# A change to a kernel

A Trainium2 kernel in Tile for eight cores. Each change is traced through the code before it is run; then its result is given, and at the end why.

## The inputs

From the reference program:

~~~python
kernel_name = 'mk_macaron_d1_jaxref_r8_393d83'
_drawn_inputs = setup_float32
def setup_float32(seed: int=0):
    np.random.seed(seed)
    _w = jnp.asarray
    def _L0_attn_setup():
        import math
        import jax, jax.numpy as jnp
        import numpy as np
        BATCH, LENGTH, D_MODEL, D_STATE = (8, 256, 128, 64)
        DT_MIN, DT_MAX = (0.001, 0.1)
        key = jax.random.key(0)
        k1, k2, k3, k4 = jax.random.split(key, 4)
        x = jax.random.normal(k1, (BATCH, LENGTH, D_MODEL), dtype=jnp.float32)
        log_dt = jax.random.uniform(k2, (D_MODEL,), dtype=jnp.float32) * (math.log(DT_MAX) - math.log(DT_MIN)) + math.log(DT_MIN)
        scale = 1.0 / math.sqrt(D_STATE)
        B = jax.random.normal(k3, (D_MODEL, D_STATE), dtype=jnp.float32) * scale
        C = jax.random.normal(k4, (D_MODEL, D_STATE), dtype=jnp.float32) * scale
        D = jnp.ones((D_MODEL,), dtype=jnp.float32)
        return {'x': x, 'log_dt': log_dt, 'B': B, 'C': C, 'D': D}
    _L0_attn_in = _L0_attn_setup()
    def _L0_ffn_setup():
        import jax, jax.numpy as jnp
        import numpy as np
        N_EMBD = 128
        N_EXPERTS = 8
        TOP_K = 2
        B, T = (4, 256)
        key = jax.random.key(0)
        ks = jax.random.split(key, 8)
        C, E, H = (N_EMBD, N_EXPERTS, 4 * N_EMBD)
        s_in = 1.0 / np.sqrt(C)
        s_hid = 1.0 / np.sqrt(H)
        x = jax.random.normal(ks[0], (B, T, C), dtype=jnp.float32)
        W1 = jax.random.uniform(ks[1], (E, C, H), minval=-s_in, maxval=s_in, dtype=jnp.float32)
        b1 = jax.random.uniform(ks[2], (E, H), minval=-s_in, maxval=s_in, dtype=jnp.float32)
        W2 = jax.random.uniform(ks[3], (E, H, C), minval=-s_hid, maxval=s_hid, dtype=jnp.float32)
        b2 = jax.random.uniform(ks[4], (E, C), minval=-s_hid, maxval=s_hid, dtype=jnp.float32)
        Wg = jax.random.uniform(ks[5], (C, E), minval=-s_in, maxval=s_in, dtype=jnp.float32)
        bg = jax.random.uniform(ks[6], (E,), minval=-s_in, maxval=s_in, dtype=jnp.float32)
        return {'x': x, 'W1': W1, 'b1': b1, 'W2': W2, 'b2': b2, 'Wg': Wg, 'bg': bg}
    _L0_ffn_in = _L0_ffn_setup()
    _d = {'L0_attn_x': _L0_attn_in['x'], 'L0_attn_log_dt': _L0_attn_in['log_dt'], 'L0_attn_B': _L0_attn_in['B'], 'L0_attn_C': _L0_attn_in['C'], 'L0_attn_D': _L0_attn_in['D'], 'L0_ffn_W1': _L0_ffn_in['W1'], 'L0_ffn_b1': _L0_ffn_in['b1'], 'L0_ffn_W2': _L0_ffn_in['W2'], 'L0_ffn_b2': _L0_ffn_in['b2'], 'L0_ffn_Wg': _L0_ffn_in['Wg'], 'L0_ffn_bg': _L0_ffn_in['bg']}
    _x0 = _d['L0_attn_x']
    _d['L0_attn_x'] = jax.random.normal(jax.random.fold_in(jax.random.key(0), 1), (16, 256, 128), dtype=_x0.dtype)
    del _x0
    return _d
def setup_float32(seed=0):
    import zlib
    import numpy as np
    out = dict(_drawn_inputs(seed))
    spreads = {'L0_attn_D': (1.0, 0.2)}
    factors = {'L0_attn_log_dt': 64.0,
     'L0_attn_B': 64.0,
     'L0_attn_C': 64.0,
     'L0_ffn_b1': 5.063,
     'L0_ffn_b2': 4.234}
    for name, (base, spread) in spreads.items():
        noise = np.random.default_rng([zlib.crc32(name.encode()), seed]).standard_normal(out[name].shape)
        drawn = base * np.exp(spread * noise) if base else spread * noise
        out[name] = jnp.asarray(drawn.astype(out[name].dtype))
    for name, factor in factors.items():
        out[name] = (out[name] * factor).astype(out[name].dtype)
    return out
def setup_inputs():
    return {k: jnp.asarray(v).astype(jnp.bfloat16) for k, v in setup_float32(0).items()}
~~~

## The kernel

This version passes the check below.

~~~python
import numpy as np
import ml_dtypes
from concourse import mybir
from concourse.masks import make_identity
BF = mybir.dt.bfloat16
F32 = mybir.dt.float32
ACT = mybir.ActivationFunctionType
OP = mybir.AluOpType
CORES = ("core_a", "core_b", "hbm")
E, H, C, L = 8, 512, 128, 256
SHIFT = 0.25
EPS = 1e-5
def input_shard_spec():
    return {
        "L0_attn_x": (CORES, None, None),
        "L0_attn_log_dt": (CORES,),
        "L0_attn_B": (CORES, None),
        "L0_attn_C": (CORES, None),
        "L0_attn_D": (CORES,),
    }
def _tables():
    p = np.arange(128)
    m = np.arange(128)
    fw = np.zeros((128, 2, 4, 128))
    iv = np.zeros((128, 4, 2, 128))
    for i in range(2):
        t = 2 * p + i
        for q in range(4):
            f = (q % 2) * 128 + m
            ang = np.pi * ((np.outer(t, 2 * f + 1)) % 1024) / 512.0
            val = np.cos(ang) if q < 2 else -np.sin(ang)
            fw[:, i, q, :] = val
            iv[:, q, i, :] = val.T / 256.0
    return fw.astype(ml_dtypes.bfloat16), iv.astype(ml_dtypes.bfloat16)
def _ap(h):
    return h[tuple(slice(None) for _ in h.shape)]
def kernel(tc, ins, outs):
    nc = tc.nc
    x_d = _ap(ins["L0_attn_x"])
    out_d = _ap(outs[0])
    fw_np, iv_np = _tables()
    fw_d = nc.inline_tensor(fw_np, name="dft_fw")
    iv_d = nc.inline_tensor(iv_np, name="dft_iv")
    with (
        tc.sbuf_pool(name="const", bufs=1) as cp,
        tc.sbuf_pool(name="work", bufs=2) as wp,
        tc.sbuf_pool(name="hbuf", bufs=3) as hp,
        tc.psum_pool(name="ph", bufs=2) as php,
        tc.psum_pool(name="py", bufs=2) as pyp,
        tc.psum_pool(name="pm", bufs=2) as pmp,
    ):
        x_sb = cp.tile([128, 2, 2, 128], BF, name="x_sb")
        ldt = cp.tile([8, 2], BF, name="ldt")
        b_sb = cp.tile([8, 2, 64], BF, name="b_sb")
        c_sb = cp.tile([8, 2, 64], BF, name="c_sb")
        d_sb = cp.tile([1, 16], BF, name="d_sb")
        wg_sb = cp.tile([128, 8], BF, name="wg_sb")
        bg_sb = cp.tile([1, 8], BF, name="bg_sb")
        b1_sb = cp.tile([1, E, H], BF, name="b1_sb")
        b2_sb = cp.tile([8, 128], BF, name="b2_sb")
        GR = [(0, 1), (1, 2), (2, 4), (4, 8)]
        w1r = [cp.tile([128, hi - lo, H], BF, name=f"w1r{lo}") for lo, hi in GR]
        w2s = [cp.tile([128, hi - lo, 4, 128], BF, name=f"w2s{lo}") for lo, hi in GR]
        fw = cp.tile([128, 2, 4, 128], BF, name="fw")
        iv = cp.tile([128, 4, 2, 128], BF, name="iv")
        grp = {e: (g, e - lo) for g, (lo, hi) in enumerate(GR) for e in range(lo, hi)}
        w1_d = _ap(ins["L0_ffn_W1"])
        w2_d = _ap(ins["L0_ffn_W2"])
        def load_w1(eng, g):
            lo, hi = GR[g]
            eng.dma_start(out=w1r[g][:], in_=w1_d[lo:hi].rearrange("e c h -> c e h"))
        def load_w2(eng, g):
            lo, hi = GR[g]
            eng.dma_start(out=w2s[g][:], in_=w2_d[lo:hi].rearrange("e (p k) c -> p e k c", k=4))
        nc.sync.dma_start(out=x_sb[:], in_=x_d.rearrange("b (p i) c -> p b i c", i=2))
        nc.scalar.dma_start(out=b1_sb[:], in_=_ap(ins["L0_ffn_b1"])[None, :, :])
        nc.gpsimd.dma_start(out=wg_sb[:], in_=_ap(ins["L0_ffn_Wg"]))
        nc.gpsimd.dma_start(out=bg_sb[:], in_=_ap(ins["L0_ffn_bg"])[None, :])
        nc.gpsimd.dma_start(out=ldt[:], in_=_ap(ins["L0_attn_log_dt"]).rearrange("(h d) -> d h", h=2))
        nc.gpsimd.dma_start(out=b_sb[:], in_=_ap(ins["L0_attn_B"]).rearrange("(h d) n -> d h n", h=2))
        nc.gpsimd.dma_start(out=c_sb[:], in_=_ap(ins["L0_attn_C"]).rearrange("(h d) n -> d h n", h=2))
        nc.gpsimd.dma_start(out=d_sb[:], in_=_ap(ins["L0_attn_D"])[None, :])
        nc.gpsimd.dma_start(out=b2_sb[:], in_=_ap(ins["L0_ffn_b2"]))
        load_w1(nc.sync, 0)
        load_w2(nc.scalar, 0)
        load_w1(nc.sync, 1)
        load_w2(nc.scalar, 1)
        load_w1(nc.sync, 2)
        load_w2(nc.sync, 2)
        nc.sync.dma_start(out=fw[:], in_=_ap(fw_d))
        load_w1(nc.sync, 3)
        load_w2(nc.sync, 3)
        nc.sync.dma_start(out=iv[:], in_=_ap(iv_d))
        idf = cp.tile([128, 128], F32, name="idf")
        make_identity(nc, idf[:])
        idf = idf[:]
        idb = cp.tile([128, 128], BF, name="idb")
        nc.vector.tensor_copy(idb[:], idf)
        cen = cp.tile([128, 128], BF, name="cen")
        nc.vector.tensor_scalar(cen[:], idf, -1.0 / 128, None, op0=OP.add)
        posr = cp.tile([1, 128], BF, name="posr")
        nc.vector.memset(posr[:], 1.0 / (128 * SHIFT))
        negs = cp.tile([128, 128], BF, name="negs")
        nc.vector.memset(negs[:], -SHIFT)
        oner = cp.tile([1, 128], BF, name="oner")
        nc.vector.memset(oner[:], 1.0)
        nhalf = cp.tile([128, 4], F32, name="nhalf")
        nc.vector.memset(nhalf[:], -0.5)
        iota8 = cp.tile([128, 8], F32, name="iota8")
        nc.gpsimd.iota(iota8[:], pattern=[[1, 8]], base=0, channel_multiplier=0, allow_small_or_imprecise_dtypes=True)
        np1 = cp.tile([8, 2, 64], F32, name="np1")
        nc.gpsimd.iota(np1[:], pattern=[[0, 2], [1, 64]], base=1, channel_multiplier=0, allow_small_or_imprecise_dtypes=True)
        kk = cp.tile([128, 2, 128], F32, name="kk")
        nc.gpsimd.iota(kk[:], pattern=[[1, 2], [2, 128]], base=0, channel_multiplier=0, allow_small_or_imprecise_dtypes=True)
        kk_sb = kk[:].rearrange("a i p -> a (i p)")
        pg = pmp.tile([128, 8], F32, tag="m", name="pg")
        nc.tensor.matmul(pg[:], negs[:], wg_sb[:], start=True, stop=False)
        nc.tensor.matmul(pg[:], oner[:], bg_sb[:], start=False, stop=True)
        bgb = cp.tile([128, 8], F32, name="bgb")
        nc.vector.tensor_copy(bgb[:], pg[:])
        w1p = [cp.tile([128, 4, 128], BF, name=f"w1p{e}") for e in range(E)]
        def prep_w1(e):
            g, o = grp[e]
            pr = pmp.tile([128, H], F32, tag="m", name="pr")
            nc.tensor.matmul(pr[:], cen[:], w1r[g][:, o, :], start=True, stop=False)
            nc.tensor.matmul(pr[:], posr[:], b1_sb[:, e, :], start=False, stop=True)
            src = pr[:].rearrange("c (p k) -> c k p", k=4)
            if e % 2 == 0:
                nc.vector.tensor_copy(w1p[e][:], src)
            else:
                nc.scalar.copy(w1p[e][:], src)
        kh = cp.tile([128, 4, 16], BF, name="kh")
        khall = cp.tile([128, 8, 4, 16], BF, name="khall")
        ka = cp.tile([128, 4, 8, 16], BF, name="ka")
        kb = cp.tile([128, 4, 8, 16], BF, name="kb")
        def ssm_kernel():
            dt = wp.tile([8, 2], F32, name="dt")
            nc.scalar.activation(dt[:], ldt[:], ACT.Exp)
            nc.vector.tensor_scalar(dt[:], dt[:], -0.5, None, op0=OP.mult)
            z = wp.tile([8, 2, 64], F32, name="z")
            nc.vector.tensor_tensor(z[:], np1[:], dt[:].unsqueeze(2).to_broadcast([8, 2, 64]), op=OP.mult)
            ia = wp.tile([8, 128], F32, name="ia")
            nc.vector.reciprocal(ia[:], np1[:].rearrange("d h n -> d (h n)"))
            ez = wp.tile([8, 128], F32, name="ez")
            th = wp.tile([8, 128], F32, name="th")
            zf = z[:].rearrange("d h n -> d (h n)")
            nc.scalar.activation(ez[:], zf, ACT.Exp)
            nc.scalar.activation(th[:], zf, ACT.Tanh, scale=0.5)
            cb = wp.tile([8, 128], F32, name="cb")
            nc.vector.scalar_tensor_tensor(cb[:], ez[:], 1.0, th[:], op0=OP.add, op1=OP.mult)
            nc.vector.scalar_tensor_tensor(cb[:], cb[:], -2.0, ia[:], op0=OP.mult, op1=OP.mult)
            nc.vector.tensor_tensor(cb[:], cb[:], b_sb[:].rearrange("d h n -> d (h n)"), op=OP.mult)
            nc.vector.tensor_tensor(cb[:], cb[:], c_sb[:].rearrange("d h n -> d (h n)"), op=OP.mult)
            lz = wp.tile([8, 128], F32, name="lz")
            nc.vector.tensor_scalar(lz[:], zf, float(np.log(1e-10)), None, op0=OP.max)
            pt = pmp.tile([128, 16], F32, tag="m", name="pt")
            nc.tensor.transpose(pt[:, 0:8], lz[:], idf[0:8, 0:8])
            nc.tensor.transpose(pt[:, 8:16], cb[:], idf[0:8, 0:8])
            lt = wp.tile([128, 8], F32, name="lt")
            nc.vector.tensor_copy(lt[:], pt[:, 0:8])
            cbt = wp.tile([128, 8, 2], BF, name="cbt")
            nc.vector.memset(cbt[:], 0.0)
            nc.vector.tensor_copy(cbt[0:64, :, 0], pt[0:64, 8:16])
            nc.vector.tensor_copy(cbt[64:128, :, 1], pt[64:128, 8:16])
            pw = cp.tile([128, 8, 256], BF, name="pw")
            for g in range(2):
                ar = wp.tile([128, 4, 256], F32, tag="ar", name="ar")
                nc.gpsimd.tensor_tensor(ar[:], kk_sb.unsqueeze(1).to_broadcast([128, 4, 256]),
                                        lt[:, 4 * g:4 * g + 4].unsqueeze(2).to_broadcast([128, 4, 256]), op=OP.mult)
                nc.scalar.activation(pw[:, 4 * g:4 * g + 4, :], ar[:], ACT.Exp)
            pk = pmp.tile([128, 2, 2, 8], F32, tag="m", name="pk")
            for i in range(2):
                for d in range(8):
                    nc.tensor.matmul(pk[:, i, :, d], pw[:, d, 128 * i:128 * i + 128], cbt[:, d, :], start=True, stop=True)
            ks = wp.tile([128, 2, 16], BF, name="ks")
            nc.vector.tensor_copy(ks[:], pk[:].rearrange("p i h d -> p i (h d)"))
            nc.vector.tensor_tensor(ks[0:1, 0, :], pk[0:1, 0].rearrange("p h d -> p (h d)"), d_sb[:], op=OP.add)
            pf = pmp.tile([128, 4, 16], F32, tag="m", name="pf")
            for q in range(4):
                for i in range(2):
                    nc.tensor.matmul(pf[:, q, :], fw[:, i, q, :], ks[:, i, :], start=(i == 0), stop=(i == 1))
            nc.vector.tensor_copy(kh[:], pf[:])
            with tc.collective(replica_groups=[list(range(8))], shared_outs=[khall[:]], sems=1) as cc:
                (recv,) = cc.sems
                cc.remote_dma_broadcast_einops(khall[:].rearrange("p r q d -> p r (q d)"), kh[:].rearrange("p q d -> p (q d)"),
                                               remote_sem=recv, repeat="R p f -> S p R f")
                cc.wait_inc(recv, 16, acquire=[khall[:]])
            v = khall[:].rearrange("p r q d -> p q r d")
            nc.gpsimd.tensor_copy(ka[:, 0:2], v[:, 0:2])
            nc.gpsimd.tensor_copy(ka[:, 2:4], v[:, 0:2])
            nc.gpsimd.tensor_copy(kb[:, 0:2], v[:, 2:4])
            nc.gpsimd.tensor_scalar(kb[:, 2:4], v[:, 2:4], -1.0, None, op0=OP.mult)
        def layer_norm(src, tagp):
            st = wp.tile([128, 2, 6], F32, tag="st", name="st")
            mv = wp.tile([128, 2, 2], F32, tag="mv", name="mv")
            for i in range(2):
                nc.vector.bn_stats(st[:, i, :], src[:, i, :])
                nc.vector.bn_aggr(mv[:, i, :], st[:, i, :])
            ve = wp.tile([128, 2], F32, tag="ve", name="ve")
            nc.gpsimd.tensor_scalar(ve[:], mv[:, :, 1], EPS, None, op0=OP.add)
            rs = wp.tile([128, 2], F32, tag="rs", name="rs")
            nc.gpsimd.tensor_tensor(rs[:], ve[:], nhalf[:, 0:2], op=OP.pow)
            xn = wp.tile([128, 2, 128], BF, tag="xn", name="xn")
            for i in range(2):
                nc.vector.tensor_scalar(xn[:, i, :], src[:, i, :], mv[:, i, 0:1], rs[:, i:i + 1], op0=OP.subtract, op1=OP.mult)
            return xn
        def ln_gate(src):
            xn = layer_norm(src, "f")
            pt = pmp.tile([128, 256], BF, tag="m", name="ptx")
            for i in range(2):
                nc.tensor.transpose(pt[:, 128 * i:128 * i + 128], xn[:, i, :], idb[:])
            xT = wp.tile([128, 256], BF, tag="xT", name="xT")
            nc.scalar.activation(xT[:], pt[:], ACT.Copy, bias=SHIFT)
            plg = pmp.tile([128, 2, 8], F32, tag="m", name="plg")
            for i in range(2):
                nc.tensor.matmul(plg[:, i, :], xT[:, 128 * i:128 * i + 128], wg_sb[:], start=True, stop=True)
            lg = wp.tile([128, 2, 8], F32, tag="lg", name="lg")
            nc.vector.tensor_tensor(lg[:], plg[:], bgb[:].unsqueeze(1).to_broadcast([128, 2, 8]), op=OP.add)
            m8 = wp.tile([128, 2, 8], F32, tag="m8", name="m8")
            ix = wp.tile([128, 2, 8], mybir.dt.uint32, tag="ix", name="ix")
            for i in range(2):
                nc.vector.max(m8[:, i, :], lg[:, i, :])
            for i in range(2):
                nc.vector.max_index(ix[:, i, :], m8[:, i, :], lg[:, i, :])
            df = wp.tile([128, 2, 8], F32, tag="df", name="df")
            nc.vector.tensor_tensor(df[:], m8[:], m8[:, :, 0:1].to_broadcast([128, 2, 8]), op=OP.subtract)
            ex = wp.tile([128, 2, 8], F32, tag="ex", name="ex")
            nc.scalar.activation(ex[:], df[:], ACT.Exp)
            sm = wp.tile([128, 2], F32, tag="sm", name="sm")
            nc.vector.reduce_sum(sm[:], ex[:], axis=mybir.AxisListType.X)
            rc = wp.tile([128, 2], F32, tag="rc", name="rc")
            nc.vector.reciprocal(rc[:], sm[:])
            dp = wp.tile([128, 2], F32, tag="dp", name="dp")
            nc.vector.scalar_tensor_tensor(dp[:], ex[:, :, 1], -1.0, rc[:], op0=OP.add, op1=OP.mult)
            tp = wp.tile([128, 2], F32, tag="tp", name="tp")
            nc.scalar.activation(tp[:], dp[:], ACT.Tanh, scale=-0.5)
            w12 = wp.tile([128, 2, 2], F32, tag="w12", name="w12")
            nc.vector.tensor_scalar(w12[:, :, 0], tp[:], 0.25, 0.25, op0=OP.mult, op1=OP.add)
            nc.vector.tensor_scalar(w12[:, :, 1], tp[:], -0.25, 0.25, op0=OP.mult, op1=OP.add)
            eq = wp.tile([128, 2, 2, 8], F32, tag="eq", name="eq")
            nc.vector.tensor_tensor(eq[:], iota8[:].unsqueeze(1).unsqueeze(1).to_broadcast([128, 2, 2, 8]),
                                    ix[:, :, 0:2].unsqueeze(3).to_broadcast([128, 2, 2, 8]), op=OP.is_equal)
            nc.vector.tensor_tensor(eq[:], eq[:], w12[:].unsqueeze(3).to_broadcast([128, 2, 2, 8]), op=OP.mult)
            ww = wp.tile([128, 2, 8], F32, tag="ww", name="ww")
            nc.vector.tensor_tensor(ww[:], eq[:, :, 0], eq[:, :, 1], op=OP.add)
            pwT = pmp.tile([8, 256], F32, tag="m", name="pwT")
            for i in range(2):
                nc.tensor.transpose(pwT[:, 128 * i:128 * i + 128], ww[:, i, :], idf)
            wT = wp.tile([8, 256], BF, tag="wT", name="wT")
            nc.scalar.copy(wT[:], pwT[:])
            pb = pmp.tile([128, 2, 128], F32, tag="m", name="pb")
            for i in range(2):
                nc.tensor.matmul(pb[:, i, :], wT[:, 128 * i:128 * i + 128], b2_sb[:], start=True, stop=True)
            acc = wp.tile([128, 2, 128], F32, tag="acc", name="acc")
            nc.vector.tensor_tensor(acc[:], pb[:], src, op=OP.add)
            return xT, ww, acc
        def experts(state, last):
            xT, ww, acc = state
            for e in range(E):
                ph = php.tile([128, 4, 256], F32, tag="h", name="ph")
                for k in range(4):
                    nc.tensor.matmul(ph[:, k, :], w1p[e][:, k, :], xT[:], start=True, stop=True)
                h = hp.tile([128, 4, 256], BF, tag="hb", name="h")
                nc.scalar.activation(h[:], ph[:], ACT.Relu)
                py = pyp.tile([128, 2, 128], F32, tag="y", name="py")
                g, o = grp[e]
                for i in range(2):
                    for k in range(4):
                        nc.tensor.matmul(py[:, i, :], h[:, k, 128 * i:128 * i + 128], w2s[g][:, o, k, :],
                                         start=(k == 0), stop=(k == 3))
                if e == E - 1 and last is not None:
                    nxt = last
                else:
                    nxt = wp.tile([128, 2, 128], F32, tag=f"acc{e % 2}", name="nxt")[:]
                for i in range(2):
                    nc.vector.scalar_tensor_tensor(nxt[:, i, :], py[:, i, :], ww[:, i, e:e + 1], acc[:, i, :], op0=OP.mult, op1=OP.add)
                acc = nxt
            return acc
        def conv(src):
            xn = layer_norm(src, "c")
            px = pmp.tile([128, 4, 128], F32, tag="m", name="px")
            for q in range(4):
                for i in range(2):
                    nc.tensor.matmul(px[:, q, :], fw[:, i, q, :], xn[:, i, :], start=(i == 0), stop=(i == 1))
            ya = wp.tile([128, 4, 128], BF, tag="ya", name="ya")
            yb = wp.tile([128, 4, 128], BF, tag="yb", name="yb")
            pxf = px[:]
            kaf = ka[:].rearrange("p q r d -> p q (r d)")
            kbf = kb[:].rearrange("p q r d -> p q (r d)")
            nc.vector.tensor_tensor(ya[:], pxf, kaf, op=OP.mult)
            nc.vector.tensor_tensor(yb[:, 2:4], pxf[:, 0:2], kbf[:, 0:2], op=OP.mult)
            nc.vector.tensor_tensor(yb[:, 0:2], pxf[:, 2:4], kbf[:, 2:4], op=OP.mult)
            yy = wp.tile([128, 4, 128], BF, tag="yy", name="yy")
            nc.vector.tensor_tensor(yy[:], ya[:], yb[:], op=OP.add)
            po = pmp.tile([128, 2, 128], F32, tag="m", name="po")
            for i in range(2):
                for q in range(4):
                    nc.tensor.matmul(po[:, i, :], iv[:, q, i, :], yy[:, q, :], start=(q == 0), stop=(q == 3))
            x2 = wp.tile([128, 2, 128], F32, tag="x2", name="x2")
            nc.vector.tensor_tensor(x2[:], po[:], src, op=OP.add)
            return x2[:]
        ob = [cp.tile([128, 2, 128], BF, name=f"ob{b}") for b in range(2)]
        oa = [cp.tile([128, 8, 256], BF, name=f"oa{b}") for b in range(2)]
        def send(b):
            with tc.collective(replica_groups=[list(range(8))], shared_outs=[oa[b][:]], sems=1) as cc:
                (recv,) = cc.sems
                cc.remote_dma_broadcast_einops(oa[b][:], ob[b][:].rearrange("p i c -> p (i c)"), remote_sem=recv, repeat="R p f -> S p R f")
                cc.wait_inc(recv, 16, acquire=[oa[b][:]])
            nc.sync.dma_start(out=out_d.rearrange("(r b) (p i) c -> b p r (i c)", b=2, i=2)[b], in_=oa[b][:])
        s0 = ln_gate(x_sb[:, 0])
        for e in range(E):
            prep_w1(e)
        ssm_kernel()
        s1 = ln_gate(x_sb[:, 1])
        x1 = experts(s0, None)
        t0 = ln_gate(conv(x1))
        x1 = experts(s1, None)
        t1 = ln_gate(conv(x1))
        experts(t0, ob[0][:])
        send(0)
        experts(t1, ob[1][:])
        send(1)
~~~

## The check

Each version is built for the chip and then run in the instruction-level simulator with its race detector on. The run must end, and the outputs must be finite and agree with the reference within bounds. A version can fail by a data race, a semaphore race, a deadlock, NaN or inf, wrong values, a read of memory that it has not written, or a refusal by the build. The simulator fills memory that was never written with NaN and refuses most reads of bytes that still belong to an earlier tile. Tile gives a tile its slot at its first write; tiles of one tag take their slots in the order in which the code first writes them, while other ready work may be reordered; a deadlock over slots is found when the kernel is built.

## Change 1, to the kernel above

~~~diff
--- before.py
+++ after.py
@@ -44,7 +44,7 @@
     with (
         tc.sbuf_pool(name="const", bufs=1) as cp,
         tc.sbuf_pool(name="work", bufs=2) as wp,
-        tc.sbuf_pool(name="hbuf", bufs=3) as hp,
+        tc.sbuf_pool(name="hbuf", bufs=6) as hp,
         tc.psum_pool(name="ph", bufs=2) as php,
         tc.psum_pool(name="py", bufs=2) as pyp,
         tc.psum_pool(name="pm", bufs=2) as pmp,
@@ -74,26 +74,25 @@
             eng.dma_start(out=w2s[g][:], in_=w2_d[lo:hi].rearrange("e (p k) c -> p e k c", k=4))
         nc.sync.dma_start(out=x_sb[:], in_=x_d.rearrange("b (p i) c -> p b i c", i=2))
         nc.scalar.dma_start(out=b1_sb[:], in_=_ap(ins["L0_ffn_b1"])[None, :, :])
-        nc.gpsimd.dma_start(out=wg_sb[:], in_=_ap(ins["L0_ffn_Wg"]))
-        nc.gpsimd.dma_start(out=bg_sb[:], in_=_ap(ins["L0_ffn_bg"])[None, :])
-        nc.gpsimd.dma_start(out=ldt[:], in_=_ap(ins["L0_attn_log_dt"]).rearrange("(h d) -> d h", h=2))
-        nc.gpsimd.dma_start(out=b_sb[:], in_=_ap(ins["L0_attn_B"]).rearrange("(h d) n -> d h n", h=2))
-        nc.gpsimd.dma_start(out=c_sb[:], in_=_ap(ins["L0_attn_C"]).rearrange("(h d) n -> d h n", h=2))
-        nc.gpsimd.dma_start(out=d_sb[:], in_=_ap(ins["L0_attn_D"])[None, :])
-        nc.gpsimd.dma_start(out=b2_sb[:], in_=_ap(ins["L0_ffn_b2"]))
         load_w1(nc.sync, 0)
-        load_w2(nc.scalar, 0)
+        nc.scalar.dma_start(out=wg_sb[:], in_=_ap(ins["L0_ffn_Wg"]))
+        load_w2(nc.sync, 0)
+        nc.scalar.dma_start(out=ldt[:], in_=_ap(ins["L0_attn_log_dt"]).rearrange("(h d) -> d h", h=2))
         load_w1(nc.sync, 1)
-        load_w2(nc.scalar, 1)
+        nc.scalar.dma_start(out=b_sb[:], in_=_ap(ins["L0_attn_B"]).rearrange("(h d) n -> d h n", h=2))
+        nc.sync.dma_start(out=c_sb[:], in_=_ap(ins["L0_attn_C"]).rearrange("(h d) n -> d h n", h=2))
+        load_w2(nc.sync, 1)
         load_w1(nc.sync, 2)
         load_w2(nc.sync, 2)
         nc.sync.dma_start(out=fw[:], in_=_ap(fw_d))
         load_w1(nc.sync, 3)
         load_w2(nc.sync, 3)
         nc.sync.dma_start(out=iv[:], in_=_ap(iv_d))
-        idf = cp.tile([128, 128], F32, name="idf")
-        make_identity(nc, idf[:])
-        idf = idf[:]
+        idft = cp.tile([128, 128], F32, name="idft")
+        idf = idft[:]
+        nc.vector.memset(idf, 0.0)
+        nc.gpsimd.affine_select(out=idf, in_=idf, compare_op=OP.not_equal, fill=1.0, base=0,
+                                pattern=[[-1, 128]], channel_multiplier=1)
         idb = cp.tile([128, 128], BF, name="idb")
         nc.vector.tensor_copy(idb[:], idf)
         cen = cp.tile([128, 128], BF, name="cen")
@@ -108,17 +107,22 @@
         nc.vector.memset(nhalf[:], -0.5)
         iota8 = cp.tile([128, 8], F32, name="iota8")
         nc.gpsimd.iota(iota8[:], pattern=[[1, 8]], base=0, channel_multiplier=0, allow_small_or_imprecise_dtypes=True)
-        np1 = cp.tile([8, 2, 64], F32, name="np1")
-        nc.gpsimd.iota(np1[:], pattern=[[0, 2], [1, 64]], base=1, channel_multiplier=0, allow_small_or_imprecise_dtypes=True)
-        kk = cp.tile([128, 2, 128], F32, name="kk")
-        nc.gpsimd.iota(kk[:], pattern=[[1, 2], [2, 128]], base=0, channel_multiplier=0, allow_small_or_imprecise_dtypes=True)
-        kk_sb = kk[:].rearrange("a i p -> a (i p)")
-        pg = pmp.tile([128, 8], F32, tag="m", name="pg")
-        nc.tensor.matmul(pg[:], negs[:], wg_sb[:], start=True, stop=False)
-        nc.tensor.matmul(pg[:], oner[:], bg_sb[:], start=False, stop=True)
+        np1 = cp.tile([8, 64], F32, name="np1")
+        nc.gpsimd.iota(np1[:], pattern=[[1, 64]], base=1, channel_multiplier=0, allow_small_or_imprecise_dtypes=True)
+        kk = cp.tile([128, 128], F32, name="kk")
+        nc.gpsimd.iota(kk[:], pattern=[[2, 128]], base=0, channel_multiplier=0, allow_small_or_imprecise_dtypes=True)
+        ia = cp.tile([8, 64], F32, name="ia")
+        nc.vector.reciprocal(ia[:], np1[:])
+        nc.gpsimd.dma_start(out=bg_sb[:], in_=_ap(ins["L0_ffn_bg"])[None, :])
+        nc.gpsimd.dma_start(out=b2_sb[:], in_=_ap(ins["L0_ffn_b2"]))
+        nc.gpsimd.dma_start(out=d_sb[:], in_=_ap(ins["L0_attn_D"])[None, :])
         bgb = cp.tile([128, 8], F32, name="bgb")
-        nc.vector.tensor_copy(bgb[:], pg[:])
         w1p = [cp.tile([128, 4, 128], BF, name=f"w1p{e}") for e in range(E)]
+        def gate_bias():
+            pg = pmp.tile([128, 8], F32, tag="m", name="pg")
+            nc.tensor.matmul(pg[:], negs[:], wg_sb[:], start=True, stop=False)
+            nc.tensor.matmul(pg[:], oner[:], bg_sb[:], start=False, stop=True)
+            nc.vector.tensor_copy(bgb[:], pg[:])
         def prep_w1(e):
             g, o = grp[e]
             pr = pmp.tile([128, H], F32, tag="m", name="pr")
@@ -136,45 +140,59 @@
         def ssm_kernel():
             dt = wp.tile([8, 2], F32, name="dt")
             nc.scalar.activation(dt[:], ldt[:], ACT.Exp)
-            nc.vector.tensor_scalar(dt[:], dt[:], -0.5, None, op0=OP.mult)
+            yield
             z = wp.tile([8, 2, 64], F32, name="z")
-            nc.vector.tensor_tensor(z[:], np1[:], dt[:].unsqueeze(2).to_broadcast([8, 2, 64]), op=OP.mult)
-            ia = wp.tile([8, 128], F32, name="ia")
-            nc.vector.reciprocal(ia[:], np1[:].rearrange("d h n -> d (h n)"))
+            nc.vector.scalar_tensor_tensor(z[:], np1[:].unsqueeze(1).to_broadcast([8, 2, 64]), -0.5,
+                                           dt[:].unsqueeze(2).to_broadcast([8, 2, 64]), op0=OP.mult, op1=OP.mult)
+            zf = z[:].rearrange("d h n -> d (h n)")
+            lz = wp.tile([8, 128], F32, name="lz")
+            nc.vector.tensor_scalar(lz[:], zf, float(np.log(1e-10)), None, op0=OP.max)
+            ca = wp.tile([8, 2, 64], F32, name="ca")
+            nc.vector.tensor_tensor(ca[:], b_sb[:], c_sb[:], op=OP.mult)
+            nc.vector.scalar_tensor_tensor(ca[:], ca[:], -2.0, ia[:].unsqueeze(1).to_broadcast([8, 2, 64]), op0=OP.mult, op1=OP.mult)
             ez = wp.tile([8, 128], F32, name="ez")
             th = wp.tile([8, 128], F32, name="th")
-            zf = z[:].rearrange("d h n -> d (h n)")
             nc.scalar.activation(ez[:], zf, ACT.Exp)
             nc.scalar.activation(th[:], zf, ACT.Tanh, scale=0.5)
+            yield
             cb = wp.tile([8, 128], F32, name="cb")
             nc.vector.scalar_tensor_tensor(cb[:], ez[:], 1.0, th[:], op0=OP.add, op1=OP.mult)
-            nc.vector.scalar_tensor_tensor(cb[:], cb[:], -2.0, ia[:], op0=OP.mult, op1=OP.mult)
-            nc.vector.tensor_tensor(cb[:], cb[:], b_sb[:].rearrange("d h n -> d (h n)"), op=OP.mult)
-            nc.vector.tensor_tensor(cb[:], cb[:], c_sb[:].rearrange("d h n -> d (h n)"), op=OP.mult)
-            lz = wp.tile([8, 128], F32, name="lz")
-            nc.vector.tensor_scalar(lz[:], zf, float(np.log(1e-10)), None, op0=OP.max)
+            nc.vector.tensor_tensor(cb[:], cb[:], ca[:].rearrange("d h n -> d (h n)"), op=OP.mult)
+            yield
             pt = pmp.tile([128, 16], F32, tag="m", name="pt")
             nc.tensor.transpose(pt[:, 0:8], lz[:], idf[0:8, 0:8])
             nc.tensor.transpose(pt[:, 8:16], cb[:], idf[0:8, 0:8])
-            lt = wp.tile([128, 8], F32, name="lt")
-            nc.vector.tensor_copy(lt[:], pt[:, 0:8])
-            cbt = wp.tile([128, 8, 2], BF, name="cbt")
+            lt = wp.tile([128, 16], F32, name="lt")
+            nc.vector.tensor_copy(lt[:], pt[:])
+            ar = wp.tile([128, 8, 128], F32, name="ar")
+            pw = wp.tile([128, 8, 128], BF, name="pw")
+            for g in range(2):
+                nc.gpsimd.tensor_tensor(ar[:, 4 * g:4 * g + 4], kk[:].unsqueeze(1).to_broadcast([128, 4, 128]),
+                                        lt[:, 4 * g:4 * g + 4].unsqueeze(2).to_broadcast([128, 4, 128]), op=OP.mult)
+            yield
+            el = wp.tile([128, 8], F32, name="el")
+            nc.scalar.activation(el[:], lt[:, 0:8], ACT.Exp)
+            cbt = wp.tile([128, 2, 8, 2], BF, name="cbt")
             nc.vector.memset(cbt[:], 0.0)
-            nc.vector.tensor_copy(cbt[0:64, :, 0], pt[0:64, 8:16])
-            nc.vector.tensor_copy(cbt[64:128, :, 1], pt[64:128, 8:16])
-            pw = cp.tile([128, 8, 256], BF, name="pw")
+            for h in range(2):
+                r = slice(64 * h, 64 * h + 64)
+                nc.vector.tensor_copy(cbt[r, 0, :, h], lt[r, 8:16])
+                nc.vector.tensor_tensor(cbt[r, 1, :, h], lt[r, 8:16], el[r, :], op=OP.mult)
+            yield
+            yield
             for g in range(2):
-                ar = wp.tile([128, 4, 256], F32, tag="ar", name="ar")
-                nc.gpsimd.tensor_tensor(ar[:], kk_sb.unsqueeze(1).to_broadcast([128, 4, 256]),
-                                        lt[:, 4 * g:4 * g + 4].unsqueeze(2).to_broadcast([128, 4, 256]), op=OP.mult)
-                nc.scalar.activation(pw[:, 4 * g:4 * g + 4, :], ar[:], ACT.Exp)
+                nc.scalar.activation(pw[:, 4 * g:4 * g + 4], ar[:, 4 * g:4 * g + 4], ACT.Exp)
+                yield
+            yield
             pk = pmp.tile([128, 2, 2, 8], F32, tag="m", name="pk")
-            for i in range(2):
-                for d in range(8):
-                    nc.tensor.matmul(pk[:, i, :, d], pw[:, d, 128 * i:128 * i + 128], cbt[:, d, :], start=True, stop=True)
+            for d in range(8):
+                for i in range(2):
+                    nc.tensor.matmul(pk[:, i, :, d], pw[:, d, :], cbt[:, i, d, :], start=True, stop=True)
             ks = wp.tile([128, 2, 16], BF, name="ks")
             nc.vector.tensor_copy(ks[:], pk[:].rearrange("p i h d -> p i (h d)"))
             nc.vector.tensor_tensor(ks[0:1, 0, :], pk[0:1, 0].rearrange("p h d -> p (h d)"), d_sb[:], op=OP.add)
+            yield
+            yield
             pf = pmp.tile([128, 4, 16], F32, tag="m", name="pf")
             for q in range(4):
                 for i in range(2):
@@ -190,27 +208,37 @@
             nc.gpsimd.tensor_copy(ka[:, 2:4], v[:, 0:2])
             nc.gpsimd.tensor_copy(kb[:, 0:2], v[:, 2:4])
             nc.gpsimd.tensor_scalar(kb[:, 2:4], v[:, 2:4], -1.0, None, op0=OP.mult)
-        def layer_norm(src, tagp):
+        def layer_norm(src, res):
             st = wp.tile([128, 2, 6], F32, tag="st", name="st")
             mv = wp.tile([128, 2, 2], F32, tag="mv", name="mv")
             for i in range(2):
                 nc.vector.bn_stats(st[:, i, :], src[:, i, :])
+            for i in range(2):
                 nc.vector.bn_aggr(mv[:, i, :], st[:, i, :])
             ve = wp.tile([128, 2], F32, tag="ve", name="ve")
             nc.gpsimd.tensor_scalar(ve[:], mv[:, :, 1], EPS, None, op0=OP.add)
             rs = wp.tile([128, 2], F32, tag="rs", name="rs")
             nc.gpsimd.tensor_tensor(rs[:], ve[:], nhalf[:, 0:2], op=OP.pow)
+            yield
+            yield
+            yield
             xn = wp.tile([128, 2, 128], BF, tag="xn", name="xn")
             for i in range(2):
                 nc.vector.tensor_scalar(xn[:, i, :], src[:, i, :], mv[:, i, 0:1], rs[:, i:i + 1], op0=OP.subtract, op1=OP.mult)
-            return xn
-        def ln_gate(src):
-            xn = layer_norm(src, "f")
+            res["xn"] = xn
+            yield
+        def ln_xt(src, res):
+            yield from layer_norm(src, res)
+            xn = res["xn"]
             pt = pmp.tile([128, 256], BF, tag="m", name="ptx")
             for i in range(2):
                 nc.tensor.transpose(pt[:, 128 * i:128 * i + 128], xn[:, i, :], idb[:])
             xT = wp.tile([128, 256], BF, tag="xT", name="xT")
             nc.scalar.activation(xT[:], pt[:], ACT.Copy, bias=SHIFT)
+            res["xT"] = xT
+            yield
+        def gate(src, res):
+            xT = res["xT"]
             plg = pmp.tile([128, 2, 8], F32, tag="m", name="plg")
             for i in range(2):
                 nc.tensor.matmul(plg[:, i, :], xT[:, 128 * i:128 * i + 128], wg_sb[:], start=True, stop=True)
@@ -220,85 +248,125 @@
             ix = wp.tile([128, 2, 8], mybir.dt.uint32, tag="ix", name="ix")
             for i in range(2):
                 nc.vector.max(m8[:, i, :], lg[:, i, :])
-            for i in range(2):
-                nc.vector.max_index(ix[:, i, :], m8[:, i, :], lg[:, i, :])
             df = wp.tile([128, 2, 8], F32, tag="df", name="df")
             nc.vector.tensor_tensor(df[:], m8[:], m8[:, :, 0:1].to_broadcast([128, 2, 8]), op=OP.subtract)
+            yield
             ex = wp.tile([128, 2, 8], F32, tag="ex", name="ex")
             nc.scalar.activation(ex[:], df[:], ACT.Exp)
+            for i in range(2):
+                nc.vector.max_index(ix[:, i, :], m8[:, i, :], lg[:, i, :])
+            eq = wp.tile([128, 2, 2, 8], F32, tag="eq", name="eq")
+            nc.vector.tensor_tensor(eq[:], iota8[:].unsqueeze(1).unsqueeze(1).to_broadcast([128, 2, 2, 8]),
+                                    ix[:, :, 0:2].unsqueeze(3).to_broadcast([128, 2, 2, 8]), op=OP.is_equal)
+            yield
             sm = wp.tile([128, 2], F32, tag="sm", name="sm")
             nc.vector.reduce_sum(sm[:], ex[:], axis=mybir.AxisListType.X)
             rc = wp.tile([128, 2], F32, tag="rc", name="rc")
             nc.vector.reciprocal(rc[:], sm[:])
             dp = wp.tile([128, 2], F32, tag="dp", name="dp")
             nc.vector.scalar_tensor_tensor(dp[:], ex[:, :, 1], -1.0, rc[:], op0=OP.add, op1=OP.mult)
+            yield
             tp = wp.tile([128, 2], F32, tag="tp", name="tp")
             nc.scalar.activation(tp[:], dp[:], ACT.Tanh, scale=-0.5)
+            yield
             w12 = wp.tile([128, 2, 2], F32, tag="w12", name="w12")
             nc.vector.tensor_scalar(w12[:, :, 0], tp[:], 0.25, 0.25, op0=OP.mult, op1=OP.add)
             nc.vector.tensor_scalar(w12[:, :, 1], tp[:], -0.25, 0.25, op0=OP.mult, op1=OP.add)
-            eq = wp.tile([128, 2, 2, 8], F32, tag="eq", name="eq")
-            nc.vector.tensor_tensor(eq[:], iota8[:].unsqueeze(1).unsqueeze(1).to_broadcast([128, 2, 2, 8]),
-                                    ix[:, :, 0:2].unsqueeze(3).to_broadcast([128, 2, 2, 8]), op=OP.is_equal)
             nc.vector.tensor_tensor(eq[:], eq[:], w12[:].unsqueeze(3).to_broadcast([128, 2, 2, 8]), op=OP.mult)
             ww = wp.tile([128, 2, 8], F32, tag="ww", name="ww")
             nc.vector.tensor_tensor(ww[:], eq[:, :, 0], eq[:, :, 1], op=OP.add)
+            res["ww"] = ww
+            yield
             pwT = pmp.tile([8, 256], F32, tag="m", name="pwT")
             for i in range(2):
                 nc.tensor.transpose(pwT[:, 128 * i:128 * i + 128], ww[:, i, :], idf)
             wT = wp.tile([8, 256], BF, tag="wT", name="wT")
-            nc.scalar.copy(wT[:], pwT[:])
+            nc.vector.tensor_copy(wT[:], pwT[:])
+            yield
             pb = pmp.tile([128, 2, 128], F32, tag="m", name="pb")
             for i in range(2):
                 nc.tensor.matmul(pb[:, i, :], wT[:, 128 * i:128 * i + 128], b2_sb[:], start=True, stop=True)
             acc = wp.tile([128, 2, 128], F32, tag="acc", name="acc")
             nc.vector.tensor_tensor(acc[:], pb[:], src, op=OP.add)
-            return xT, ww, acc
-        def experts(state, last):
-            xT, ww, acc = state
-            for e in range(E):
-                ph = php.tile([128, 4, 256], F32, tag="h", name="ph")
-                for k in range(4):
-                    nc.tensor.matmul(ph[:, k, :], w1p[e][:, k, :], xT[:], start=True, stop=True)
-                h = hp.tile([128, 4, 256], BF, tag="hb", name="h")
-                nc.scalar.activation(h[:], ph[:], ACT.Relu)
-                py = pyp.tile([128, 2, 128], F32, tag="y", name="py")
-                g, o = grp[e]
-                for i in range(2):
-                    for k in range(4):
-                        nc.tensor.matmul(py[:, i, :], h[:, k, 128 * i:128 * i + 128], w2s[g][:, o, k, :],
-                                         start=(k == 0), stop=(k == 3))
-                if e == E - 1 and last is not None:
-                    nxt = last
-                else:
-                    nxt = wp.tile([128, 2, 128], F32, tag=f"acc{e % 2}", name="nxt")[:]
-                for i in range(2):
-                    nc.vector.scalar_tensor_tensor(nxt[:, i, :], py[:, i, :], ww[:, i, e:e + 1], acc[:, i, :], op0=OP.mult, op1=OP.add)
-                acc = nxt
-            return acc
-        def conv(src):
-            xn = layer_norm(src, "c")
+            res["acc"] = acc
+            yield
+        def conv(src, res):
+            yield from layer_norm(src, res)
+            xn = res["xn"]
             px = pmp.tile([128, 4, 128], F32, tag="m", name="px")
             for q in range(4):
                 for i in range(2):
                     nc.tensor.matmul(px[:, q, :], fw[:, i, q, :], xn[:, i, :], start=(i == 0), stop=(i == 1))
+            yield
             ya = wp.tile([128, 4, 128], BF, tag="ya", name="ya")
             yb = wp.tile([128, 4, 128], BF, tag="yb", name="yb")
-            pxf = px[:]
             kaf = ka[:].rearrange("p q r d -> p q (r d)")
             kbf = kb[:].rearrange("p q r d -> p q (r d)")
-            nc.vector.tensor_tensor(ya[:], pxf, kaf, op=OP.mult)
-            nc.vector.tensor_tensor(yb[:, 2:4], pxf[:, 0:2], kbf[:, 0:2], op=OP.mult)
-            nc.vector.tensor_tensor(yb[:, 0:2], pxf[:, 2:4], kbf[:, 2:4], op=OP.mult)
+            nc.vector.tensor_tensor(ya[:], px[:], kaf, op=OP.mult)
+            yield
+            nc.vector.tensor_tensor(yb[:, 2:4], px[:, 0:2], kbf[:, 0:2], op=OP.mult)
+            nc.vector.tensor_tensor(yb[:, 0:2], px[:, 2:4], kbf[:, 2:4], op=OP.mult)
+            yield
             yy = wp.tile([128, 4, 128], BF, tag="yy", name="yy")
             nc.vector.tensor_tensor(yy[:], ya[:], yb[:], op=OP.add)
+            yield
             po = pmp.tile([128, 2, 128], F32, tag="m", name="po")
             for i in range(2):
                 for q in range(4):
                     nc.tensor.matmul(po[:, i, :], iv[:, q, i, :], yy[:, q, :], start=(q == 0), stop=(q == 3))
+            yield
             x2 = wp.tile([128, 2, 128], F32, tag="x2", name="x2")
             nc.vector.tensor_tensor(x2[:], po[:], src, op=OP.add)
-            return x2[:]
+            res["x2"] = x2[:]
+        def experts(res, last, lag, first=False, side=None):
+            xT = res["xT"]
+            hs = {}
+            for step in range(E + lag):
+                e = step
+                if e < E:
+                    ph = php.tile([128, 4, 256], F32, tag="h", name="ph")
+                    for k in range(4):
+                        nc.tensor.matmul(ph[:, k, :], w1p[e][:, k, :], xT[:], start=True, stop=True)
+                    hs[e] = hp.tile([128, 4, 256], BF, tag="hb", name="h")
+                    nc.scalar.activation(hs[e][:], ph[:], ACT.Relu)
+                    yield
+                    if first and e + 2 < E:
+                        prep_w1(e + 2)
+                e = step - lag
+                if e >= 0:
+                    while "acc" not in res:
+                        next(side)
+                    acc = res["acc"][:] if e == 0 else res["nxt"]
+                    py = pyp.tile([128, 2, 128], F32, tag="y", name="py")
+                    g, o = grp[e]
+                    for i in range(2):
+                        for k in range(4):
+                            nc.tensor.matmul(py[:, i, :], hs[e][:, k, 128 * i:128 * i + 128], w2s[g][:, o, k, :],
+                                             start=(k == 0), stop=(k == 3))
+                    if e == E - 1 and last is not None:
+                        nxt = last
+                    else:
+                        nxt = wp.tile([128, 2, 128], F32, tag=f"acc{e % 2}", name="nxt")[:]
+                    for i in range(2):
+                        nc.vector.scalar_tensor_tensor(nxt[:, i, :], py[:, i, :], res["ww"][:, i, e:e + 1], acc[:, i, :], op0=OP.mult, op1=OP.add)
+                    res["nxt"] = nxt
+                    yield
+        def chain(*gens):
+            for g in gens:
+                yield from g
+        def lazy(f, *args):
+            yield from f(*args)
+        def run(main, *sides):
+            sides = list(sides)
+            for _ in main:
+                for s in list(sides):
+                    if next(s, "end") == "end":
+                        sides.remove(s)
+            return sides
+        def drain(gens):
+            for g in gens:
+                for _ in g:
+                    pass
         ob = [cp.tile([128, 2, 128], BF, name=f"ob{b}") for b in range(2)]
         oa = [cp.tile([128, 8, 256], BF, name=f"oa{b}") for b in range(2)]
         def send(b):
@@ -307,16 +375,34 @@
                 cc.remote_dma_broadcast_einops(oa[b][:], ob[b][:].rearrange("p i c -> p (i c)"), remote_sem=recv, repeat="R p f -> S p R f")
                 cc.wait_inc(recv, 16, acquire=[oa[b][:]])
             nc.sync.dma_start(out=out_d.rearrange("(r b) (p i) c -> b p r (i c)", b=2, i=2)[b], in_=oa[b][:])
-        s0 = ln_gate(x_sb[:, 0])
-        for e in range(E):
-            prep_w1(e)
-        ssm_kernel()
-        s1 = ln_gate(x_sb[:, 1])
-        x1 = experts(s0, None)
-        t0 = ln_gate(conv(x1))
-        x1 = experts(s1, None)
-        t1 = ln_gate(conv(x1))
-        experts(t0, ob[0][:])
-        send(0)
-        experts(t1, ob[1][:])
-        send(1)
+        def side2(src, res):
+            yield from conv(src, res)
+            yield from ln_xt(res["x2"], res)
+            res["go"] = True
+            yield from gate(res["x2"], res)
+        EN = mybir.EngineType
+        with tc.manual_schedule(engines={EN.PE, EN.Activation, EN.DVE}):
+            ssm = ssm_kernel()
+            r0, r1 = {}, {}
+            next(ssm)
+            prep_w1(0)
+            head = ln_xt(x_sb[:, 0], r0)
+            next(head)
+            prep_w1(1)
+            for _ in head:
+                next(ssm)
+            gate_bias()
+            g0 = gate(x_sb[:, 0], r0)
+            left = run(experts(r0, None, 3, True, g0), g0, ssm, chain(ln_xt(x_sb[:, 1], r1), lazy(gate, x_sb[:, 1], r1)))
+            drain(left)
+            q0, q1 = {}, {}
+            left = run(experts(r1, None, 1), side2(r0["nxt"], q0))
+            while "xT" not in q0:
+                next(left[0])
+            left2 = run(experts(q0, ob[0][:], 1, False, left[0] if left else None), *left, side2(r1["nxt"], q1))
+            send(0)
+            while "xT" not in q1:
+                next(left2[0])
+            left3 = run(experts(q1, ob[1][:], 1, False, left2[0] if left2 else None), *left2)
+            drain(left3)
+            send(1)
~~~

### Trace

1. Hunks in order.
 - `hp` goes from 3 to 6 buffers.
 - Small loads change queue and order, among them `wg_sb`, `ldt`, `b_sb` and `c_sb`.
 - The identity `idf` is built by `memset` plus `affine_select`.
 - `np1` becomes [8,64], `kk` becomes [128,128] with only even indices, and `ia` moves to `cp`.
 - The `pg` work moves into `gate_bias()`.
 - `ssm_kernel`, `layer_norm`, `ln_xt`, `gate`, `conv` and `experts` become generators, with a `lag` between the first and second matmul of an expert.
 - `wT` is copied on VectorE.
 - The tail interleaves the generators under `manual_schedule` for PE, Activation and DVE.

2. Identity and constants. `affine_select` keeps the 0.0 where p - col is not 0 and fills 1.0 on the diagonal, after a `memset` of the whole tile. `idb` and `cen` read it afterwards. `bgb` is written in `gate_bias()`, which is called before any `gate` step runs. `wg_sb`, `bg_sb`, `b2_sb`, `d_sb`, `ldt`, `b_sb` and `c_sb` each still have one load before their first use. The element-wise `ldt` load moves to the ACT queue: 16 two-byte descriptors, far below the 65,535 limit.

3. SSM algebra. Before, `pw` held exp(lz*(2p+i)) for both i. Now `pw[:, d, :]` holds exp(lz*2p), and `cbt[:, 1]` is multiplied by `el` = exp(lz). The product is the same for i=1. `ca` = b*c*(-2)*ia and `cb` = (ez+1)*th*ca restore the old product; z = np1*(-0.5)*exp(log_dt) also matches. The factor 64 drives log_dt to about -147 or below, so dt underflows, z is 0 and every exponential is 1: nothing overflows. The matmul writes `pk[:, i, :, d]`, two columns, from [128,128] by [128,2]; shapes agree. In the slices `r` at 0 and 64, `cbt`, `lt` and `el` all start in one quadrant.

4. Generator counts. `ln_xt` yields 5 times: 4 in `layer_norm` and 1 after `xT`. `next(head)` takes the first, so the `for _ in head` loop calls `next(ssm)` 4 times. `ssm_kernel` yields 11 times; one was taken before, so it stands at yield 5 and no StopIteration occurs. `experts` yields 8+8 = 16 times. `ssm` needs 7 more calls, and the chain for `r1` needs 13, so both end inside the first run. `gate` sets `acc` before its seventh yield, so `while "acc" not in res: next(side)` cannot run off the end.

5. First run, lag 3. Step 0 writes `ph` with `w1p[0]`, then calls `prep_w1(2)`; step 1 uses `w1p[1]`, prepared before the run; step 5 prepares 7, which step 7 uses. At step 3 expert 0 needs `acc`: four side rounds have passed, and the loop carries `g0` to its seventh yield, which gives `ww` and `acc`. About 4 `h` tiles are live, below 6. The last trip, step 10, takes expert 7.

6. Is there a cycle over tag `"m"`, with 2 slots, now that three engines issue in written order? `pr`, `pg`, `pt`, `pk`, `pf`, `ptx`, `plg`, `pwT` and `pb` are all written and read inside one generator step. Only `px` (steps 5 to 7 of `conv`) and `po` (steps 9 to 10) live across yields. In the run over `r1` there is only `side2` of `q0`. It reaches step 14 for `xT`, 15 for `plg` and 16 for the exponential, when the run ends with `left` holding it.

7. In the run over `q0` the leftover gate resumes at its third step beside a new `conv`. Two side rounds bring it to the tanh; at main step 1, expert 0 needs `acc`, and the inner loop finishes `pwT` and `pb`. `conv` is then only at its second step, before `px` at its fifth. So `px` never competes even with the gate. One held tile plus at most one short one fits 2 slots.

8. Tag `acc1`, 2 slots: `r0["nxt"]` is expert 7's tile and is read until `x2` at side step 10. Meanwhile expert 1 of `r1` takes the slot that expert 5 of `r0` freed. Expert 3's tile is first written after 8 yields, while the `r0` tile is still live. Would it have to wait for `x2`, later on the same VectorE queue? Expert 1's tile was last read by expert 2's `scalar_tensor_tensor`, already issued, so a free slot exists. A slot is taken from those free at the first write, not by fixed rotation, so it takes that one. Expert 5 comes after 12 yields, past `x2`. The same counts hold for `r1["nxt"]` in the `q0` run.

9. Other tags with 2 slots. `xT` of `q0` is written in the `r1` run; `r0`'s reads are all issued. `xT` of `q1` is written in the `q0` run, with `r1`'s finished. `x2` of `q0` is last read by `gate` for `acc`, before `x2` of `q1`. `mv` and `rs` live across three yields, but only one `layer_norm` is open at a time. `ww` and `acc` follow `xT`'s pattern.

10. PSUM banks: `ph` 2x2, `py` 2x1, `pm` 2x1, total 8. `ph(e)` waits on the relu of e-2, and `py(e)` on the VectorE add of e-2, both earlier in written order. Each `start=True` in a shared bank comes after the previous group there has ended, so clearing its bits harms nothing; the Trainium skill's PSUM page says that only open groups lose their sums.

11. Collectives: `kh` is filled by work issued before it, and `ka`/`kb` are read by the first `conv`, issued after `drain(left)`. `send(0)` follows the last write of `ob[0]`; no later GpSimd work feeds `ob[0]`. How `manual_schedule` treats the collective's own instructions is not printed. The growth in SBUF is about 6 KiB for `h`, with `kk` and `pw` shrinking.

12. Weighing: no missing writer, no illegal operand and no value change was found. The riskiest new access is expert 3's write to an `acc1` tile while `r0["nxt"]` is still to be read by `nc.vector.tensor_tensor(x2[:], po[:], src, op=OP.add)`; the issued read of expert 1's tile through `acc = res["acc"][:] if e == 0 else res["nxt"]` frees the other slot. The version should pass; a deadlock is the remaining risk.

Verdict before the run: it passes the check (chance of passing: 82 in 100).

### Result

The version passed the check.

## Why change 1 passed

A near version deadlocked:

~~~text
concourse.bass_interp.DeadlockException: Deadlock detected!
Tile h_330 (needed by I-331, InstActivation from kernel.py::331) is waiting for a slot of tag 'hb' of pool 'hbuf' (bufs=3); all of that tag's slots are held by h_262, h_294, h_312.
If the tiles on a line above must be live at the same time, raise bufs= for their tag or give some of them another tag.
Core 0, ins I-333, InstActivation from kernel.py::270 deadlocked waiting for instruction I-331, InstActivation from kernel.py::331 to start in instruction I-333
Core 0, ins I-340, InstTensorCopy from kernel.py::135 deadlocked waiting for instruction I-333, InstActivation from kernel.py::270 to start in instruction I-340
[cut]
~~~

From that version to this one:

~~~diff
--- before.py
+++ after.py
@@ -45,5 +45,5 @@
         tc.sbuf_pool(name="const", bufs=1) as cp,
         tc.sbuf_pool(name="work", bufs=2) as wp,
-        tc.sbuf_pool(name="hbuf", bufs=3) as hp,
+        tc.sbuf_pool(name="hbuf", bufs=6) as hp,
         tc.psum_pool(name="ph", bufs=2) as php,
         tc.psum_pool(name="py", bufs=2) as pyp,
~~~

In the first run, `experts(r0, None, 3, True, g0)` writes `hs[e]` at step `e` and reads it at step `e + 3`. Step 3 therefore writes the fourth `h` before expert 0's second matmuls are issued, so four tiles are live at once. The line `tc.sbuf_pool(name="hbuf", bufs=6) as hp` gives all four a slot.

The near version kept `bufs=3`. Its message says `h_330` waits while `h_262`, `h_294` and `h_312` hold every slot. Line 331 counts to the Relu, 270 to the `ACT.Tanh` in `gate`, and 135 to `nc.scalar.copy(w1p[e][:], src)`.

The likely cycle is as follows.
- The step-3 Relu needs the slot of expert 0's `h`, freed only by expert 0's `py` matmuls.
- Those matmuls are issued after `while "acc" not in res: next(side)`, so on PE they follow the `pwT` transposes.
- The transposes need `ww`, which needs the tanh.
- The tanh is issued in the fourth side round, behind that Relu on Activation.

The rule fits the code's issue order under `tc.manual_schedule` and the message: a tile's slot is freed only after its last access, here its last reader. The earlier kernel also had three buffers, but it wrote and consumed each `h` in the same iteration.

On a chip. No chip run of this version is shown, and a pass in the simulator leaves that open.

The trace in hindsight. The forecast was right. Step 5 decided it: "About 4 `h` tiles are live, below 6" is exactly the count that three buffers cannot hold. It did not follow the cycle that a shortage would close, and step 12 named the `acc1` write as the riskiest access instead.

One step is false. Step 11 says "with `kk` and `pw` shrinking". The `pw` tile halves from 4096 to 2048 bytes per partition, but it moves from `cp` with 1 buffer to `wp` with 2, so its total stays 4096. Of the two, only `kk` shrinks, from 1024 to 512.

Step 8's slot taken from those free, and step 11's unprinted handling of the collectives under `manual_schedule`, are consistent with the pass. The other counts hold on recount.

To carry over. When a change delays a tile's reader by a lag and fixes the issue order of engines, count the tiles live at the first full lag (here lag + 1 = 4) against `bufs`. Then check whether work issued between the new write and the oldest tile's reader depends on an engine that the new write would block.
